# A change to a kernel

A Trainium2 kernel in Tile for eight cores. Each change is traced through the code before it is run; then its result is given, and at the end why.

## The inputs

From the reference program:

~~~python
kernel_name = 'mk_prb_d2_jaxref_r8_932597'
~~~

The reference program's inputs, by name, type and shape, before any split over the cores:

~~~text
L0_attn_x: bfloat16 [2, 1024, 512]
L0_attn_Wq: bfloat16 [512, 512]
L0_attn_bq: bfloat16 [512]
L0_attn_Wk: bfloat16 [512, 16]
L0_attn_bk: bfloat16 [16]
L0_attn_Wv: bfloat16 [512, 16]
L0_attn_bv: bfloat16 [16]
L0_attn_Wo: bfloat16 [512, 512]
L0_attn_bo: bfloat16 [512]
L0_ffn_w_gate_up: bfloat16 [2752, 512]
L0_ffn_w_down: bfloat16 [512, 1376]
L1_attn_Wq: bfloat16 [512, 512]
L1_attn_Wk: bfloat16 [512, 128]
L1_attn_Wv: bfloat16 [512, 128]
L1_attn_Wo: bfloat16 [512, 512]
L1_ffn_W_base: bfloat16 [512, 512]
L1_ffn_b_base: bfloat16 [512]
L1_ffn_W_router: bfloat16 [8, 512]
L1_ffn_lora_A: bfloat16 [8, 16, 512]
L1_ffn_lora_B: bfloat16 [8, 512, 16]
~~~

## The kernel

This version passes the check below. Parts that the changes do not touch are left out, as marked.

~~~python
import numpy as np
from concourse import bass, mybir
BF = mybir.dt.bfloat16
F32 = mybir.dt.float32
U32 = mybir.dt.uint32
ACT = mybir.ActivationFunctionType
OP = mybir.AluOpType
EPS = 1e-5
WGU = 4 * 344
WMI = 4 * 81
WDN = 12 * 64
WLB = 64
WTOT = WGU + WMI + WDN + WLB
OM = WGU
OD = WGU + WMI
OL = WGU + WMI + WDN
KV0 = 256 + 34
KV1 = 128 + 136
def input_shard_spec():
    s = ("core_a", "core_b", "hbm")
    return {
        "L0_ffn_w_gate_up": (s, None),
        "L0_ffn_w_down": (s, None),
        "L1_ffn_W_base": (s, None),
        "L1_ffn_W_router": (s, None),
        "L1_ffn_lora_A": (s, None, None),
        "L1_ffn_lora_B": (None, s, None),
    }
def _rope_tables():
    inv = 1.0 / 10000.0 ** (np.arange(0, 16, 2, dtype=np.float32) / np.float32(16))
    ang = np.arange(1024, dtype=np.float32)[:, None] * inv[None, :].astype(np.float32)
    cos, sin = np.cos(ang).astype(np.float32), np.sin(ang).astype(np.float32)
    r = np.arange(128)
    pair = (r % 16) // 2
    c = cos[:, pair].T
    s = sin[:, pair].T * np.where(r % 2 == 0, 1.0, -1.0)[:, None]
    both = np.stack([c, s]).astype(np.float32)
    return np.ascontiguousarray(both.reshape(2, 128, 8, 128).transpose(2, 1, 0, 3))
def _perm():
    p = np.zeros((128, 128), np.float32)
    r = np.arange(128)
    p[r, r ^ 1] = 1.0
    return p
def _fallback_tables():
    q = 128.0 * np.arange(8, dtype=np.float32)[:, None, None] + np.arange(128, dtype=np.float32)[None, :, None]
    rel = q - 128.0 * np.arange(8, dtype=np.float32)[None, None, :]
    return np.ascontiguousarray(rel), np.tile(np.arange(128, dtype=np.float32), (128, 1))
def _core_table():
    t = np.zeros((8, 128, 8), np.float32)
    r = np.arange(128)
    for pid in range(8):
        j = pid % 4
        for k in range(1, 4):
            t[pid, :, k - 1] = 1.0 if (j + k) % 4 > j else 0.0
            t[pid, :, k + 2] = 1.0 - t[pid, 0, k - 1]
        t[pid, :, 6] = (r // 16) % 2 == 0
        t[pid, :, 7] = (r // 16) % 2 == 1
    return t
def kernel(tc, ins, outs):
# ... lines 60 to 64 left out
    with ExitStack() as es:
        pool = es.enter_context(tc.sbuf_pool(name="main", bufs=1))
        work = es.enter_context(tc.sbuf_pool(name="work", bufs=2))
# ... lines 68 to 72 left out
        def T(name, shape, dt=BF):
            return pool.tile(list(shape), dt, name=name)
# ... lines 75 to 94 left out
        sems = cc.sems
        def bcast(k, dst, src):
            cc.remote_dma_broadcast_einops(dst, src, remote_sem=sems[k], repeat="R p f -> S p R f")
            cc.wait_inc(sems[k], 16, acquire=[dst])
        ps = nc.sync.partition_id()
        offB = nc.sync.snap((ps + (ps & 4)) * 128)
# ... lines 101 to 109 left out
        wps = psS3.tile([128, 1536], F32, name="s3")
# ... lines 111 to 113 left out
        for c in range(2):
            nc.sync.dma_start(out=xs[c][:], in_=x[bass.ds(offs[c], 128), :])
        def ld(name, shape, src, eng=None, dt=BF):
            t = T(name, shape, dt)
            (eng or nc.sync).dma_start(out=t[:], in_=src)
            return t
        def row(name, src, n, eng=None):
            return ld(name, [128, n], src[:].unsqueeze(0).to_broadcast([128, n]), eng)
        wk = ld("wk", [128, 4, 16], ins["L0_attn_Wk"][:].rearrange("(k p) n -> p k n", p=128), nc.scalar)
# ... lines 123 to 146 left out
        wo1 = T("wo1", [128, 4, 512])
# ... lines 148 to 172 left out
        ident = T("ident", [128, 128])
# ... lines 174 to 199 left out
        kv1s = [T("kv1sB", [128, KV1]), T("kv1sA", [128, KV1])]
        for c in range(2):
            nc.gpsimd.memset(kv1s[c][:, 128:264], 1.0)
        def misc(shape, dt=F32):
            return psM.tile(shape, dt, name="misc")
        def ln_stats(src):
            st = work.tile([128, 6], F32, name="bnst")
            nc.vector.bn_stats(st[:], src)
            mv = work.tile([128, 2], F32, name="bnmv")
            nc.vector.bn_aggr(mv[:], st[:])
            ve = work.tile([128, 1], F32, name="bnve")
            nc.vector.tensor_scalar(out=ve[:], in0=mv[:, 1:2], scalar1=EPS, scalar2=None, op0=OP.add)
            rs = work.tile([128, 1], F32, name="bnrs")
            nc.gpsimd.tensor_tensor(out=rs[:], in0=ve[:], in1=mhalf[:], op=OP.pow)
            return mv, rs
        def ln_apply(src, mr):
            xn = work.tile([128, 512], BF, name="xn")
            nc.vector.tensor_scalar(
                out=xn[:], in0=src, scalar1=mr[0][:, 0:1], scalar2=mr[1][:, 0:1], op0=OP.subtract, op1=OP.mult
            )
            return xn
        def ln_T(xn, tp):
            for k in range(4):
                nc.tensor.transpose(tp[:, k, :], xn[:, 128 * k : 128 * k + 128], ident[:])
        xnT = T("xnT", [128, 4, 2, 128])
        Q0 = [T("Q0B", [128, 2, 4, 128]), T("Q0A", [128, 2, 4, 128])]
        kvp = psA.tile([128, 512], F32, name="acc")
        def k0():
            xa = [xnT[:, k].rearrange("p c n -> p (c n)") for k in range(4)]
            for k in range(4):
                nc.tensor.matmul(kvp[:, 0:256], lhsT=wkr[:, k], rhs=xa[k], start=(k == 0), stop=False)
            nc.tensor.matmul(kvp[:, 0:256], lhsT=bkr[:], rhs=inv[:], start=False, stop=True)
# ... lines 232 to 245 left out
        def q0_mm(c, qp, ct, o=0):
            for k in range(4):
                nc.tensor.matmul(qp[:, ct - o, :], lhsT=wq[:, k, 128 * ct : 128 * ct + 128], rhs=xnT[:, k, c], start=(k == 0), stop=False)
            nc.tensor.matmul(qp[:, ct - o, :], lhsT=bq[:, 128 * ct : 128 * ct + 128], rhs=inv[:, 0:128], start=False, stop=True)
        def q0_ev(c, qp):
            for a in range(2):
                nc.vector.tensor_scalar(
                    out=Q0[c][:, a], in0=qp[:], scalar1=ctab[:, 6 + a : 7 + a], scalar2=None, op0=OP.mult
                )
# ... lines 255 to 260 left out
        gps = [psS3.tile([128, 688], BF, name="s3"), psS2.tile([128, 688], BF, name="s2")]
        def wt_gu(kk):
            tp = gps[kk][:].rearrange("p (a b) -> p a b", a=2)
            for kl in range(2):
                k = 2 * kk + kl
                for t, sz in ((0, 128), (1, 128), (2, 88)):
                    nc.tensor.transpose(
                        tp[:, kl, 128 * t : 128 * t + sz], st_gu[0:sz, t, 128 * k : 128 * k + 128], ident[0:sz, 0:sz]
                    )
            nc.scalar.activation(wsend[:, 688 * kk : 688 * kk + 688], gps[kk][:], ACT.Copy)
        def wt_m():
            tp = misc([128, 4, 82], BF)
            for k in range(4):
                nc.tensor.transpose(tp[:, k, 0:81], st_m[:, 128 * k : 128 * k + 128], ident[0:81, 0:81])
            nc.vector.tensor_copy(wsendm[:, 0:WMI].rearrange("p (k c) -> p k c", k=4), tp[:, :, 0:81])
# ... lines 276 to 291 left out
        def wt_lb():
            tp = misc([128, 64], BF)
            nc.tensor.transpose(tp[:], st_lb[:].rearrange("p e r -> p (e r)"), ident[0:64, 0:64])
            nc.vector.tensor_copy(wsendm[:, WMI : WMI + WLB], tp[:])
            bcast(9, every_m[:], wsendm[:])
# ... lines 297 to 321 left out
        def gu_w(R, t, sz, k):
            if k == 0:
                return every_g0[:, R, 128 * t : 128 * t + sz]
            return every_g1[:, R, 344 * (k - 1) + 128 * t : 344 * (k - 1) + 128 * t + sz]
        def mi_w(k, c0, c1):
            return every_m[:, :, 81 * k + c0 : 81 * k + c1]
        hT = T("hT", [128, 12, 2, 128])
        def ffn_tile(idx):
# ... lines 330 to 332 left out
            def mm(u):
                fp = misc([128, 256])
                for k in range(4):
                    nc.tensor.matmul(
                        fp[0:sz], lhsT=gu_w(R + 4 * u, t, sz, k), rhs=xnT[:, k].rearrange("p c n -> p (c n)"),
                        start=(k == 0), stop=(k == 3),
                    )
                return fp
            def p0():
                g = mm(0)
                th = work.tile([128, 256], F32, name="th")
                nc.scalar.activation(th[0:sz], g[0:sz], ACT.Tanh, scale=0.5)
                box["g"], box["th"] = g, th
            def p1():
                g, th = box["g"], box["th"]
                t1 = work.tile([128, 256], F32, name="t1")
                nc.vector.scalar_tensor_tensor(out=t1[0:sz], in0=th[0:sz], scalar=1.0, in1=g[0:sz], op0=OP.add, op1=OP.mult)
                u = mm(1)
                nc.vector.tensor_tensor(out=hT[0:sz, idx].rearrange("p c n -> p (c n)"), in0=t1[0:sz], in1=u[0:sz], op=OP.mult)
            return [p0, p1]
        okt = T("okt", [128, 12, 16], F32)
        nc.gpsimd.memset(okt[:], 1.0)
        nphase = [0]
        class Stream:
            def __init__(self):
                self.q = []
                self.cols = 0
                self.slot = 0
                self.lag = []
                self.fill = []
                self.ncap = 0
                self.warm = {}
                self.warm2 = {}
                self.late_ends = False
                self.pre = None
            def cap(self):
                return 1536 if self.ncap % 2 == 0 else 1024
            def tile(self):
                if self.pre is None:
                    if self.cap() == 1536:
                        self.pre = psS3.tile([128, 1536], F32, name="s3")
                    else:
                        self.pre = psS2.tile([128, 1024], F32, name="s2")
                return self.pre
            def prewarm(self, k):
                t = self.tile()
                for _ in range(k):
                    nc.tensor.matmul(t[:, 0:512], lhsT=inv[:, 0:128], rhs=warm[:], start=True, stop=True)
            def add(self, u):
                self.q.append(u)
                self.cols += u["cols"]
                if self.cols >= self.cap():
                    self.emit()
            def emit(self):
                if not self.q:
                    return
                us, n, cap = self.q, self.cols, self.cap()
                self.q, self.cols = [], 0
                s = self.tile()
                self.pre = None
                self.ncap += 1
                for _ in range(self.warm.get(self.slot, 0)):
                    nc.tensor.matmul(s[:, 0:512], lhsT=inv[:, 0:128], rhs=warm[:], start=True, stop=True)
                o = 0
                for u in us:
                    i = u["i"]
                    nc.tensor.matmul(
                        s[:, o : o + u["cols"]], lhsT=u["k"]()[32 * i : 32 * i + 32, :], rhs=u["q"]()[32 * i : 32 * i + 32],
                        start=(o % 512 == 0), stop=True, tile_position=(32 * i, 0), skip_group_check=True,
                    )
                    u["o"] = o
                    o += u["cols"]
                o = 0
                while o < len(us):
                    if us[o].get("mask"):
                        e = o
                        while e < len(us) and us[e].get("mask") and us[e]["o"] // 512 == us[o]["o"] // 512:
                            e += 1
                        a0, a1 = us[o]["o"], us[e - 1]["o"] + us[e - 1]["cols"]
                        nc.tensor.matmul(
                            s[:, a0:a1], lhsT=ident[:], rhs=tri[:, 0 : a1 - a0], start=False, stop=True, skip_group_check=True
                        )
                        o = e
                    else:
                        o += 1
                p = ppool.tile([128, 1536], BF, name="p")
                nc.scalar.activation(p[:, 0:n], s[:, 0:n], ACT.Exp, scale=0.25)
                self.lag.append((us, p))
                if len(self.lag) > 2:
                    self.flush()
                self.run_fill()
                if self.warm2.get(self.slot, 0):
                    d = misc([128, 512])
                for _ in range(self.warm2.get(self.slot, 0)):
                    nc.tensor.matmul(d[:], lhsT=inv[:, 0:128], rhs=warm[:], start=True, stop=True)
                self.slot += 1
            def later(self, k, f):
                self.fill.append((self.slot + k, f))
            def run_fill(self):
                self.fill.sort(key=lambda e: e[0])
                while self.fill and self.fill[0][0] <= self.slot:
                    self.fill.pop(0)[1]()
# ... lines 435 to 452 left out
            def finish(self, u):
                for acc, dst, v in u["av"]:
                    for (lft, fn) in list(acc["ends"]):
                        if acc["left"] <= lft:
                            acc["ends"].remove((lft, fn))
                            fn(acc.get())
            def drain(self):
                self.emit()
                while self.lag:
                    self.flush()
                    self.slot += 1
                    self.run_fill()
                while self.fill:
                    self.fill.pop(0)[1]()
        class Acc(dict):
            def __init__(self, left):
                super().__init__(left=left, first=True, ends=[], t=None)
            def get(self):
                if self["t"] is None:
                    self["t"] = psA.tile([128, 16, 17], F32, name="acc")
                return self["t"]
        def dst_h(t, h):
            return t[:, h, :]
        def dst_a(t, h):
            return t[:, 2 * h + 1, :]
        def dst_2(t, h):
            return t[:].rearrange("p h d -> p (h d)")[:, 34 * h : 34 * h + 34]
        st = Stream()
        def normalize(acc, dst, ni, ncol):
            nh = ni * ncol
            r = work.tile([128, 16], F32, name="rden")
            nc.vector.reciprocal(r[:, 0:nh], acc[:, :, 16])
            nc.vector.tensor_tensor(
                out=dst, in0=acc[:, :, 0:16].rearrange("p (i c) d -> p i c d", c=ncol),
                in1=r[:, 0:nh].rearrange("p (i c) -> p i c", c=ncol).unsqueeze(3).to_broadcast([128, ni, ncol, 16]), op=OP.mult,
            )
            nc.vector.tensor_tensor(out=okt[:, nphase[0], 0:nh], in0=acc[:, :, 16], in1=r[:, 0:nh], op=OP.max)
            nphase[0] += 1
        def acc_out(t):
            u = work.tile([128, 16, 17], F32, name="accS")
            nc.vector.tensor_copy(u[:], t[:])
            return u
        kvl0 = T("kvl0", [128, 3, KV0])
        def recv_kv0(t):
            nc.vector.tensor_copy(kvl0[:, t - 1, :], every_kv0[:, bass.ds(partner[t], 1), :].rearrange("p o f -> p (o f)"))
        o0 = [T("o0B", [128, 512]), T("o0A", [128, 512])]
        def phase0(c, a, on_end):
            acc = Acc(32)
            def end(t):
                if (c, a) != (1, 1):
                    t = acc_out(t)
                normalize(t, o0[c][:, 256 * a : 256 * a + 256].rearrange("p (c i d) -> p i c d", c=4, i=4), 4, 4)
                on_end(c, a)
# ... lines 506 to 519 left out
        Q1 = T("Q1", [128, 2, 2, 4, 128])
# ... lines 521 to 523 left out
        def prep_w1():
            nc.gpsimd.tensor_tensor(out=x1[0][:], in0=xs[0][:], in1=bo[:], op=OP.add)
            nc.gpsimd.tensor_copy(perm[:], permf[:])
            vq = wq1r[:].rearrange("p k (g c d) -> p k c g d", g=8, c=4)
            for k in range(4):
                for ct in range(4):
                    nc.gpsimd.tensor_copy(wq1[:, k, ct].rearrange("p (g d) -> p g d", g=8), vq[:, k, ct])
        def z_begin(c):
            zt[c] = misc([128, 512])
            if c == 1:
                nc.tensor.matmul(zt[c][:], lhsT=ident[:], rhs=xs[c][:], start=True, stop=False)
                nc.tensor.matmul(zt[c][:], lhsT=inv[:, 0:128], rhs=bo[:], start=False, stop=False)
        def z_down(c, k0_, k1_):
            for k in range(k0_, k1_):
                sz = 88 if k % 3 == 2 else 128
                nc.tensor.matmul(
                    zt[c][:], lhsT=hT[0:sz, k, c], rhs=every_d[0:sz, :, 64 * k : 64 * k + 64],
                    start=(c == 0 and k == 0), stop=False,
                )
        oTs = {}
        def z_T(c, a):
            tp = misc([128, 2, 128], BF)
            for k in range(2):
                nc.tensor.transpose(tp[:, k, :], o0[c][:, 256 * a + 128 * k : 256 * a + 128 * k + 128], ident[:])
            if (c, a) not in oTs:
                oTs[c, a] = T(f"oT{c}{a}", [128, 2, 128])
            nc.vector.tensor_copy(oTs[c, a][:], tp[:])
        def z_wo(c, a):
            for k in range(2):
                nc.tensor.matmul(zt[c][:], lhsT=oTs[c, a][:, k], rhs=wo0[:, 2 * a + k], start=False, stop=(a == 1 and k == 1))
        xn1 = {}
        mrs = {}
        def post0_ln0(c):
            if c == 0:
                nc.vector.tensor_tensor(out=x1[c][:], in0=zt[c][:], in1=x1[c][:], op=OP.add)
            mrs[c] = ln_stats(x1[c][:] if c == 0 else zt[c][:])
            if c == 1:
                nc.scalar.activation(x1[c][:], zt[c][:], ACT.Copy)
        def post0_ln1(c):
            xn1[c] = ln_apply(x1[c][:], mrs[c])
        def post0_T(c):
            tp = misc([128, 4, 128], BF)
            ln_T(xn1[c], tp)
            nc.vector.tensor_copy(xn1T[:, :, c, :], tp[:])
        def rope_begin(pa, c, n, name):
            ab = []
            for t in range(2):
                u = work.tile([128, n, 128], BF, name=f"rp{t}{name}")
                nc.vector.tensor_tensor(out=u[:], in0=pa, in1=rope[c][:, t : t + 1, :].to_broadcast([128, n, 128]), op=OP.mult)
                ab.append(u)
            return ab
        def rope_end(ab, rt):
            nc.tensor.matmul(rt, lhsT=ident[:], rhs=ab[0][:], start=True, stop=False, skip_group_check=True)
            nc.tensor.matmul(rt, lhsT=perm[:], rhs=ab[1][:], start=False, stop=True, skip_group_check=True)
            return rt
        bx = {}
        def post0_k(c):
            kp = misc([128, 2, 128])
            for k in range(4):
                nc.tensor.matmul(kp[:, 0, :], lhsT=wk1[:, k], rhs=xn1T[:, k, c], start=(k == 0), stop=(k == 3))
            bx["k", c] = rope_begin(kp[:, 0:1, :], c, 1, "k"), kp[:, 0:1, :]
            bx["v", c] = kp
        def post0_v(c):
            kp = bx["v", c]
            for k in range(4):
                nc.tensor.matmul(kp[:, 1, :], lhsT=xn1T[:, k, c], rhs=wv1[:, k], start=(k == 0), stop=(k == 3), skip_group_check=True)
            nc.vector.tensor_copy(
                kv1s[c][:, 128:264].rearrange("p (g d) -> p g d", d=17)[:, :, 0:16], kp[:, 1].rearrange("p (g d) -> p g d", d=16)
            )
        def post0_kv0(c):
            post0_k(c)
            post0_v(c)
        def post0_kv1(c, send=True):
            rt = rope_end(*bx["k", c])
            if c == 1:
                nc.scalar.activation(kv1s[c][:, 0:128].unsqueeze(1), rt, ACT.Copy)
            else:
                nc.vector.tensor_copy(kv1s[c][:, 0:128].unsqueeze(1), rt)
            if send:
                bcast(2 + c, every_kv1[:, c], kv1s[c][:])
        def post0_q0(c, h):
            qp = misc([128, 2, 128])
            for cl in range(2):
                for k in range(4):
                    nc.tensor.matmul(qp[:, cl, :], lhsT=wq1[:, k, 2 * h + cl], rhs=xn1T[:, k, c], start=(k == 0), stop=(k == 3))
            bx["q", c, h] = rope_begin(qp[:], c, 2, f"q{h}"), qp[:]
        def post0_q1(c, h, act=False, aa=(0, 1)):
            rt = bx["q", c, h][1]
            if aa[0] == 0:
                rope_end(*bx["q", c, h])
            for a in aa:
                dst = Q1[:, c, a, 2 * h : 2 * h + 2]
                if act:
                    nc.scalar.activation(dst, rt, ACT.Copy, scale=ctab[:, 6 + a : 7 + a])
                else:
                    nc.vector.tensor_scalar(out=dst, in0=rt, scalar1=ctab[:, 6 + a : 7 + a], scalar2=None, op0=OP.mult)
        def post0_x1(c):
            nc.gpsimd.tensor_tensor(out=x1[c][:], in0=x1[c][:], in1=bb[:], op=OP.add)
        loraA = T("loraA", [128, 4, 8, 16])
        def prep_lora():
            for k in range(4):
                nc.gpsimd.tensor_copy(loraA[:, k], mi_w(k, 64, 80))
        def ffn1(c):
            bxf = {}
            def s0():
                lp = misc([128, 8])
                for k in range(4):
                    nc.tensor.matmul(lp[:], lhsT=xn1T[:, k, c], rhs=mi_w(k, 80, 81).rearrange("p r o -> p (r o)"), start=(k == 0), stop=(k == 3))
                lg = work.tile([128, 8], F32, name="lg")
                nc.vector.tensor_copy(lg[:], lp[:])
                m8 = work.tile([128, 8], F32, name="m8")
                i8 = work.tile([128, 8], U32, name="i8")
                nc.vector.max_with_indices(m8[:], i8[:], lg[:])
                fi = work.tile([128, 2], F32, name="fi")
                nc.vector.tensor_copy(fi[:], i8[:, 0:2])
                dl = work.tile([128, 1], F32, name="dl")
                nc.vector.tensor_tensor(out=dl[:], in0=m8[:, 1:2], in1=m8[:, 0:1], op=OP.subtract)
                bxf["fi"], bxf["dl"] = fi, dl
            def s1():
                fi = bxf["fi"]
                ee = work.tile([128, 1], F32, name="ee")
                nc.scalar.activation(ee[:], bxf["dl"][:], ACT.Exp)
                den = work.tile([128, 1], F32, name="den")
                nc.vector.tensor_scalar(out=den[:], in0=ee[:], scalar1=1.0, scalar2=0.5, op0=OP.add, op1=OP.mult)
                w0 = work.tile([128, 1], F32, name="w0")
                nc.vector.reciprocal(w0[:], den[:])
                w1 = work.tile([128, 1], F32, name="w1")
                nc.vector.tensor_tensor(out=w1[:], in0=w0[:], in1=ee[:], op=OP.mult)
                s0_ = work.tile([128, 8], F32, name="s0")
                nc.vector.tensor_scalar(out=s0_[:], in0=iota8[:], scalar1=fi[:, 0:1], scalar2=w0[:, 0:1], op0=OP.is_equal, op1=OP.mult)
                s1_ = work.tile([128, 8], F32, name="s1")
                nc.vector.tensor_scalar(out=s1_[:], in0=iota8[:], scalar1=fi[:, 1:2], scalar2=w1[:, 0:1], op0=OP.is_equal, op1=OP.mult)
                we = work.tile([128, 8], BF, name="we")
                nc.vector.tensor_tensor(out=we[:], in0=s0_[:], in1=s1_[:], op=OP.add)
                wr = work.tile([128, 8, 16], BF, name="wr")
                nc.vector.tensor_copy(wr[:], we[:].unsqueeze(2).to_broadcast([128, 8, 16]))
                bxf["wr"] = wr
            def s2():
                hp = misc([128, 2, 128])
                nc.tensor.matmul(hp[:, 0, :], lhsT=bxf["wr"][:].rearrange("p e r -> p (e r)"), rhs=ident[:], start=True, stop=True)
                for k in range(4):
                    nc.tensor.matmul(hp[:, 1, :], lhsT=loraA[:, k].rearrange("p e r -> p (e r)"), rhs=xn1T[:, k, c], start=(k == 0), stop=(k == 3))
                wT = work.tile([128, 128], F32, name="wT")
                nc.vector.tensor_copy(wT[:], hp[:, 0, :])
                hs = work.tile([128, 128], BF, name="hs")
                nc.vector.tensor_tensor(out=hs[:], in0=hp[:, 1, :], in1=wT[:], op=OP.mult)
                bxf["hs"] = hs
            def s3(k0_, k1_):
                if k0_ == 0:
                    bxf["z"] = misc([128, 512])
                z = bxf["z"]
                for k in range(k0_, k1_):
                    nc.tensor.matmul(z[:], lhsT=xn1T[:, k, c], rhs=mi_w(k, 0, 64), start=(k == 0), stop=False)
                if k1_ == 4:
                    nc.tensor.matmul(z[:], lhsT=bxf["hs"][:], rhs=every_m[:, :, WMI : WMI + WLB], start=False, stop=True)
                    nc.vector.tensor_tensor(out=x1[c][:], in0=z[:], in1=x1[c][:], op=OP.add)
            return [s0, s1, s2, lambda: s3(0, 2), lambda: s3(2, 4)]
        KVP = T("KVP", [128, 3, KV1])
        KS = T("KS", [128, 3, 128])
        VS = T("VS", [128, 3, 8, 2, 17])
        QS = T("QS", [128, 3, 2, 4, 128])
        ev1 = every_kv1[:].rearrange("p c r f -> p (c r) f")
        def recv_cross(t):
            src = every_kv1[:, 0][:, bass.ds(partner[t], 1), :].rearrange("p o f -> p (o f)")
            nc.vector.tensor_copy(KVP[:, t - 1], src)
        def recv_sel(t):
            src = ev1[:, bass.ds(isel[t], 1), :].rearrange("p o f -> p (o f)")
            nc.vector.tensor_copy(KS[:, t - 1], src[:, 0:128])
            for a in range(2):
                m = ctab[:, t - 1 : t] if a else ctab[:, t + 2 : t + 3]
                nc.vector.tensor_scalar(out=VS[:, t - 1, :, a], in0=src[:, 128:264].rearrange("p (g d) -> p g d", d=17), scalar1=m, scalar2=None, op0=OP.mult)
        def recv_q(t, a, h):
            nc.vector.tensor_copy(
                QS[:, t - 1, a, 2 * h : 2 * h + 2].rearrange("p c n -> p (c n)"),
                Q1[:, bass.ds(qsel[t], 1), a, 2 * h : 2 * h + 2].rearrange("p o c n -> p (o c n)"),
            )
        def vg(t):
            return lambda i, a: t[:, 17 * (2 * i + a) : 17 * (2 * i + a) + 17]
        O1 = T("O1", [128, 2, 4, 128])
        o1 = [O1[:, 0], O1[:, 1]]
        pB = T("pB", [128, 2, 16, 17], F32)
        dq = []
        def diagB(a):
            acc = Acc(4)
            if a == 0:
                acc["ends"].append((0, lambda t: nc.scalar.activation(pB[:, a], t[:], ACT.Copy)))
            else:
                acc["ends"].append((0, lambda t: nc.vector.tensor_copy(pB[:, a], t[:])))
            for i in range(4):
                dq.append({
                    "i": i, "a": a, "cols": 512, "h": 4 * i, "mask": True,
                    "k": lambda: kv1s[0][:, 0:128], "q": lambda: Q1[:, 0, a].rearrange("p c n -> p (c n)"),
                    "av": [(acc, dst_h, vg(kv1s[0][:, 128:264]))],
                })
        def job(kind, t=0):
            if kind == "diagA":
                return kv1s[1][:, 0:128], Q1[:, 1], dst_a, vg(kv1s[1][:, 128:264]), True
            if kind == "own":
                return kv1s[0][:, 0:128], Q1[:, 1], dst_a, vg(kv1s[0][:, 128:264]), False
            if kind == "cross":
                return KVP[:, t - 1, 0:128], Q1[:, 1], dst_a, vg(KVP[:, t - 1, 128:264]), False
            return KS[:, t - 1], QS[:, t - 1], dst_2, lambda i, a: VS[:, t - 1, 2 * i + a].rearrange("p s d -> p (s d)"), False
        okf = T("okf", [128, 12, 16])
        ok9 = T("ok9", [128, 9], F32)
        okr = T("okr", [128, 1], F32)
        def flag_early():
            nc.vector.tensor_scalar(out=okf[:], in0=okt[:], scalar1=1.0e20, scalar2=None, op0=OP.is_le)
            nc.vector.tensor_reduce(out=ok9[:, 8:9], in_=okf[:], op=OP.min, axis=mybir.AxisListType.XY)
        def flip(ap, d):
            dims = [list(v) for v in ap.ap]
            off = ap.offset + dims[d][0] * (dims[d][1] - 1)
            dims[d][0] = -dims[d][0]
            return bass.AP(tensor=ap.tensor, offset=off, ap=dims)
        def flag_late(dst):
            nc.vector.tensor_scalar(out=ok9[:, 0:8], in0=okt[:, 11, 0:8], scalar1=1.0e20, scalar2=None, op0=OP.is_le)
            nc.vector.tensor_reduce(out=okr[:], in_=ok9[:], op=OP.min, axis=mybir.AxisListType.X)
            nc.vector.tensor_copy(dst, okr[:].to_broadcast([128, 2]))
        def phase1(ph, order, on_end):
            a, ch = ph // 2, ph % 2
            jobs = [job(*o) for o in order]
            total = 4 * len(jobs)
            acc = Acc(total)
            seq = [j[2] is dst_2 for pr in range(0, len(jobs), 2) for _ in range(4) for j in jobs[pr : pr + 2]]
            lastB = max(n for n, v in enumerate(seq) if v) + 1
            pBv = pB[:, a].rearrange("p (i c) d -> p i c d", c=4)[:, :, 2 * ch : 2 * ch + 2, :]
            def sec(t, s_):
                return t[:].rearrange("p (h s) d -> p h s d", s=2)[:, :, s_]
            def addB(out, t):
                nc.vector.tensor_tensor(
                    out=out.rearrange("p (i c) d -> p i c d", c=2), in0=sec(t, 0).rearrange("p (i c) d -> p i c d", c=2), in1=pBv, op=OP.add
                )
            def fin(t):
                t = acc_out(t)
                addB(sec(t, 0), t)
                r = work.tile([128, 16], F32, name="rden")
                nc.vector.reciprocal(r[:], t[:, :, 16])
                for s_ in range(2):
                    nc.vector.tensor_tensor(
                        out=O1[:, s_, ph].rearrange("p (h d) -> p h d", d=16), in0=sec(t, s_)[:, :, 0:16],
                        in1=r[:].rearrange("p (h s) -> p h s", s=2)[:, :, s_].unsqueeze(2).to_broadcast([128, 8, 16]), op=OP.mult,
                    )
                nc.vector.tensor_tensor(out=okt[:, nphase[0]], in0=t[:, :, 16], in1=r[:], op=OP.max)
                nphase[0] += 1
                on_end(2, ph)
            def finB(t):
                u = work.tile([128, 8, 17], F32, name="accB")
                addB(u[:], t)
                normalize(u[:], o1[0][:, ph].rearrange("p (i c d) -> p i c d", i=4, c=2), 4, 2)
                flag_early()
                on_end(0, ph)
            def finA(t):
                nphase[0] = 11
                normalize(sec(t, 1), o1[1][:, ph].rearrange("p (i c d) -> p i c d", i=4, c=2), 4, 2)
                on_end(1, ph)
            acc["ends"] += [(0, fin)] if ph < 3 else [(total - lastB, finB), (0, finA)]
            for pr in range(0, len(jobs), 2):
                for i in range(4):
                    for ks, q, dst, v, diag in jobs[pr : pr + 2]:
                        st.add({
                            "i": i, "a": a, "cols": 256, "h": 2 * i, "mask": diag,
                            "k": lambda ks=ks: ks, "q": lambda q=q: q[:, a, 2 * ch : 2 * ch + 2].rearrange("p c n -> p (c n)"),
                            "av": [(acc, dst, v)],
                        })
            st.emit()
        O1T = T("O1T", [128, 2, 4, 128])
        o1T = [O1T[:, 0], O1T[:, 1]]
        ov = out[:].rearrange("b (k p) n -> b k p n", p=128)
        def o1_T(c, ph):
            tp = misc([128, 128], BF)
            nc.tensor.transpose(tp[:], o1[c][:, ph], ident[:])
            nc.vector.tensor_copy(o1T[c][:, ph], tp[:])
        def o1_T2(ph):
            tp = misc([128, 2, 128], BF)
            for c in range(2):
                nc.tensor.transpose(tp[:, c], o1[c][:, ph], ident[:])
            nc.vector.tensor_copy(O1T[:, :, ph], tp[:])
        zl = [None, None]
        def z1_pre(c):
            zl[c] = misc([128, 512])
            for ph in range(3):
                nc.tensor.matmul(
                    zl[c][:], lhsT=o1T[c][:, ph], rhs=wo1[:, ph], start=(ph == 0), stop=False, skip_group_check=True,
                )
        def post1(c):
            z = zl[c]
            if c == 0:
                nc.tensor.matmul(z[:], lhsT=o1T[c][:, 3], rhs=wo1[:, 3], start=False, stop=True, skip_group_check=True)
                y = work.tile([128, 512], BF, name="yB")
                nc.vector.tensor_tensor(out=y[:], in0=z[:], in1=x1[c][:], op=OP.add)
                bcast(4, every_yB[:], y[:])
                for b in range(2):
                    nc.sync.dma_start(out=ov[b, 0:4].rearrange("k p n -> p k n"), in_=every_yB[:, 4 * b : 4 * b + 4])
                return
            for h in range(2):
                n0, n1 = 256 * h, 256 * h + 256
                nc.tensor.matmul(z[:, n0:n1], lhsT=o1T[c][:, 3], rhs=wo1[:, 3, n0:n1], start=False, stop=(h == 1), skip_group_check=True)
            ys = [work.tile([128, 258], BF, name="yA") for _ in range(2)]
            flag_late(ys[1][:, 256:258])
            for h in range(2):
                n0, n1 = 256 * h, 256 * h + 256
                nc.vector.tensor_tensor(out=ys[h][:, 0:256], in0=z[:, n0:n1], in1=x1[c][:, n0:n1], op=OP.add)
                bcast(5 + h, every_yA[h][:], ys[h][:, 0 : 256 + 2 * h])
            for h in range(2):
                n0, n1 = 256 * h, 256 * h + 256
                for b in range(2):
                    dst = ov[b, 4:8][:, :, n0:n1].rearrange("k p n -> p k n")
                    eng = nc.sync if b == 0 else nc.scalar
                    eng.dma_start(out=flip(dst, 1), in_=every_yA[h][:, 4 * b : 4 * b + 4, 0:256])
        badi = T("badi", [1, 1], mybir.dt.int32)
        def any_bad():
            nc.vector.tensor_reduce(out=okr[:], in_=every_yA[1][:, :, 256], op=OP.min, axis=mybir.AxisListType.X)
            cnt = misc([1, 1])
            nc.tensor.matmul(cnt[:], lhsT=okr[:], rhs=mhalf[:], start=True, stop=True)
            nc.vector.tensor_scalar(out=badi[:], in0=cnt[:], scalar1=-63.75, scalar2=None, op0=OP.is_ge)
            return nc.values_load(badi[0:1, 0:1], min_val=0, max_val=1)
        def safe_head(i, q, kk, vv, mask, dst, first, last, flip):
            s = psS3.tile([128, 1536], F32, name="s3") if flip else psS2.tile([128, 1024], F32, name="s2")
            for h in range(2):
                sl = slice(512 * h, 512 * h + 512)
                nc.tensor.matmul(s[:, sl], lhsT=q[32 * i : 32 * i + 32], rhs=kk(h, i), start=True, stop=True, tile_position=(32 * i, 0))
                if mask is not None:
                    nc.tensor.matmul(s[:, sl], lhsT=ident[:], rhs=mask[:, sl], start=False, stop=True, skip_group_check=True)
            mx = work.tile([128, 1], F32, name="bnve")
            nc.vector.tensor_reduce(out=mx[:], in_=s[:, 0:1024], op=OP.max, axis=mybir.AxisListType.X)
            nm = work.tile([128, 1], F32, name="bnrs")
            nc.vector.tensor_scalar(out=nm[:], in0=mx[:], scalar1=-0.25, scalar2=None, op0=OP.mult)
            p = ppool.tile([128, 1536], BF, name="p")
            nc.scalar.activation(p[:, 0:1024], s[:, 0:1024], ACT.Exp, scale=0.25, bias=nm[:])
            tp = misc([128, 8, 128], BF)
            for m in range(8):
                nc.tensor.transpose(tp[:, m], p[:, 128 * m : 128 * m + 128], ident[:])
            pt = ppool.tile([128, 1536], BF, name="p")
            nc.vector.tensor_copy(pt[:, 0:1024].rearrange("p (m n) -> p m n", n=128), tp[:])
            for m in range(8):
                nc.tensor.matmul(
                    dst, lhsT=pt[:, 128 * m : 128 * m + 128], rhs=vv(m), start=(first and m == 0), stop=(last and m == 7),
                    skip_group_check=True,
                )
        def safe_norm(t, dst, c0, c1):
            v = t[:].rearrange("p (i c) d -> p i c d", c=4)[:, :, c0:c1]
            n = c1 - c0
            r = work.tile([128, 16], F32, name="rden")
            rv = r[:, 0 : 4 * n].rearrange("p (i c) -> p i c", c=n)
            nc.vector.reciprocal(rv, v[:, :, :, 16])
            nc.vector.tensor_tensor(
                out=dst, in0=v[:, :, :, 0:16], in1=rv.unsqueeze(3).to_broadcast([128, 4, n, 16]), op=OP.mult
            )
        def rerun():
            sx = nc.dram_tensor("safe_x1", (16, 128, 512), F32)
            sn = nc.dram_tensor("safe_xn", (16, 128, 512), BF)
            sq = nc.dram_tensor("safe_q", (16, 128, 1024), BF)
            sk = nc.dram_tensor("safe_kv", (16, 128, KV1), BF)
            def row2(ap):
                return ap.rearrange("o p f -> p (o f)")
            kb0 = wsend[:, 0 : 4 * KV0].rearrange("p (t f) -> p t f", f=KV0)
            kb1 = hT[:].rearrange("p a b c -> p (a b c)")[:, 0 : 8 * KV1].rearrange("p (t f) -> p t f", f=KV1)
            mask = wsend[:, 0:1024]
            def tiles_of(r):
                return [r + (r & 4), (r & 4) * 2 + 7 - (r & 3)]
            with tc.For_i(0, 8, 1) as r:
# ... lines 884 to 894 left out
                for c in range(2):
# ... lines 896 to 899 left out
                    for a in range(2):
                        t = psA.tile([128, 16, 17], F32, name="acc")
# ... lines 902 to 935 left out
            with tc.For_i(0, 8, 1) as r:
# ... lines 937 to 943 left out
                for c in range(2):
                    rel = work.tile([128, 8], F32, name="lg")
# ... lines 946 to 951 left out
                    for a in range(2):
                        t = psA.tile([128, 16, 17], F32, name="acc")
# ... lines 954 to 969 left out
                    y = work.tile([128, 512], BF, name="yB")
                    nc.vector.tensor_tensor(out=y[:], in0=z[:], in1=x1[c][:], op=OP.add)
                    nc.sync.dma_start(out=ob[bass.ds(tl[c] * 128, 128), :], in_=y[:])
        def at(n, f):
            st.fill.append((n, f))
        def seq(n, fs, step=1):
            for m, f in enumerate(fs):
                at(n + m * step, f)
# ... lines 978 to 981 left out
        def q0A(h):
            if h == 0:
                qbox["q"] = misc([128, 4, 128])
            q0_mm(1, qbox["q"], 2 * h)
            q0_mm(1, qbox["q"], 2 * h + 1)
            if h == 1:
                q0_ev(1, qbox["q"])
# ... lines 989 to 992 left out
        for idx in range(12):
            seq(F0 + 2 * idx, ffn_tile(idx))
        at(14, prep_w1)
        at(26, prep_lora)
# ... lines 997 to 1008 left out
        at(Z0 + 11, lambda: post0_kv0(0))
        at(Z0 + 12, lambda: post0_q0(0, 0))
        at(Z0 + 13, lambda: post0_kv1(0))
        at(Z0 + 14, lambda: post0_q1(0, 0))
        at(Z0 + 14, lambda: post0_q0(0, 1))
        at(Z0 + 16, lambda: post0_q1(0, 1))
        at(Z0 + 15, lambda: z_begin(1))
        for r in range(6):
# ... lines 1017 to 1021 left out
        def on_end0(c, a):
            pass
# ... lines 1024 to 1035 left out
        for u in dq[0:3]:
            st.add(u)
        z_T(1, 1)
        st.prewarm(2)
        z_wo(1, 1)
        post0_ln0(1)
        for u in dq[3:5]:
            st.add(u)
        for u in dq[5:8]:
            st.add(u)
        post0_ln1(1)
        post0_T(1)
        st.prewarm(2)
        post0_q0(1, 0)
        post0_k(1)
        us, p = st.lag.pop(0)
        st.lag = [(us[:1], p), (us[1:], p)] + st.lag
        post0_q1(1, 0, True, (0,))
        st.flush()
        post0_v(1)
        post0_kv1(1)
        post0_x1(1)
        def on_end1(c, ph):
            if ph < 3:
                st.later(2, lambda: o1_T2(ph))
            elif c == 0:
                st.later(1, lambda: o1_T(0, 3))
                st.later(1, lambda: z1_pre(0))
                st.later(1, lambda: post1(0))
                st.later(2, lambda: z1_pre(1))
            else:
                while st.fill:
                    st.fill.pop(0)[1]()
                o1_T(1, 3)
                post1(1)
        base = st.slot
        for t in range(1, 4):
            at(base + 1, lambda t=t: recv_q(t, 0, 0))
            at(base + 6, lambda t=t: recv_q(t, 0, 1))
            at(base + 8, lambda t=t: recv_q(t, 1, 0))
            at(base + 9, lambda t=t: recv_q(t, 1, 1))
        at(base, lambda: post0_q1(1, 0, False, (1,)))
        at(base + 1, lambda: post0_q0(1, 1))
        at(base + 3, lambda: post0_q1(1, 1))
        for t in range(1, 4):
            at(base + 2, lambda t=t: recv_sel(t))
        for n0, c in ((base + 4, 0), (base + 12, 1)):
            for dn, f in zip((0, 1, 4, 5, 6), ffn1(c)):
                at(n0 + dn, f)
        A1 = [("own",)] + [("cross", t) for t in (1, 2, 3)]
        V1 = [("var", t) for t in (1, 2, 3)]
        for n in range(base, base + 25):
            st.warm2[n] = 1 + (n - base + st.ncap + 1) % 2
        for n in (base + 9, base + 10, base + 17, base + 18):
            st.warm2[n] = 0
        for n in range(base, base + 5):
            st.warm2[n] = 2
        st.warm2[base + 1] = 1
        st.warm[base + 25] = st.warm[base + 26] = 1
        for ph in range(3):
            phase1(ph, A1 + [("diagA",)] + V1, on_end1)
        st.late_ends = True
        phase1(3, V1 + A1 + [("diagA",)], on_end1)
        st.drain()
        with tc.If(any_bad() != 0):
            rerun()
~~~

## The check

Each version is built for the chip and then run in the instruction-level simulator with its race detector on. The run must end, and the outputs must be finite and agree with the reference within bounds. A version can fail by a data race, a semaphore race, a deadlock, NaN or inf, wrong values, a read of memory that it has not written, or a refusal by the build. The simulator fills memory that was never written with NaN and refuses most reads of bytes that still belong to an earlier tile. Tile gives a tile its slot at its first write; tiles of one tag take their slots in the order in which the code first writes them, while other ready work may be reordered; a deadlock over slots is found when the kernel is built.

## Change 1, to the kernel above

~~~diff
--- before.py
+++ after.py
@@ -717,74 +717,100 @@
                 })
         def job(kind, t=0):
             if kind == "diagA":
-                return kv1s[1][:, 0:128], Q1[:, 1], dst_a, vg(kv1s[1][:, 128:264]), True
+                return kv1s[1][:, 0:128], Q1[:, 1], dst_h, vg(kv1s[1][:, 128:264]), True
             if kind == "own":
-                return kv1s[0][:, 0:128], Q1[:, 1], dst_a, vg(kv1s[0][:, 128:264]), False
+                return kv1s[0][:, 0:128], Q1[:, 1], dst_h, vg(kv1s[0][:, 128:264]), False
             if kind == "cross":
-                return KVP[:, t - 1, 0:128], Q1[:, 1], dst_a, vg(KVP[:, t - 1, 128:264]), False
+                return KVP[:, t - 1, 0:128], Q1[:, 1], dst_h, vg(KVP[:, t - 1, 128:264]), False
             return KS[:, t - 1], QS[:, t - 1], dst_2, lambda i, a: VS[:, t - 1, 2 * i + a].rearrange("p s d -> p (s d)"), False
         okf = T("okf", [128, 12, 16])
-        ok9 = T("ok9", [128, 9], F32)
+        ok9 = T("ok9", [128, 17], F32)
+        pA = T("pA", [128, 2, 16, 17], F32)
         okr = T("okr", [128, 1], F32)
         def flag_early():
             nc.vector.tensor_scalar(out=okf[:], in0=okt[:], scalar1=1.0e20, scalar2=None, op0=OP.is_le)
-            nc.vector.tensor_reduce(out=ok9[:, 8:9], in_=okf[:], op=OP.min, axis=mybir.AxisListType.XY)
+            nc.vector.tensor_reduce(out=ok9[:, 16:17], in_=okf[:], op=OP.min, axis=mybir.AxisListType.XY)
         def flip(ap, d):
             dims = [list(v) for v in ap.ap]
             off = ap.offset + dims[d][0] * (dims[d][1] - 1)
             dims[d][0] = -dims[d][0]
             return bass.AP(tensor=ap.tensor, offset=off, ap=dims)
         def flag_late(dst):
-            nc.vector.tensor_scalar(out=ok9[:, 0:8], in0=okt[:, 11, 0:8], scalar1=1.0e20, scalar2=None, op0=OP.is_le)
+            nc.vector.tensor_scalar(out=ok9[:, 0:16], in0=okt[:, 11, :], scalar1=1.0e20, scalar2=None, op0=OP.is_le)
             nc.vector.tensor_reduce(out=okr[:], in_=ok9[:], op=OP.min, axis=mybir.AxisListType.X)
             nc.vector.tensor_copy(dst, okr[:].to_broadcast([128, 2]))
-        def phase1(ph, order, on_end):
-            a, ch = ph // 2, ph % 2
-            jobs = [job(*o) for o in order]
-            total = 4 * len(jobs)
-            acc = Acc(total)
-            seq = [j[2] is dst_2 for pr in range(0, len(jobs), 2) for _ in range(4) for j in jobs[pr : pr + 2]]
-            lastB = max(n for n, v in enumerate(seq) if v) + 1
-            pBv = pB[:, a].rearrange("p (i c) d -> p i c d", c=4)[:, :, 2 * ch : 2 * ch + 2, :]
-            def sec(t, s_):
-                return t[:].rearrange("p (h s) d -> p h s d", s=2)[:, :, s_]
-            def addB(out, t):
-                nc.vector.tensor_tensor(
-                    out=out.rearrange("p (i c) d -> p i c d", c=2), in0=sec(t, 0).rearrange("p (i c) d -> p i c d", c=2), in1=pBv, op=OP.add
-                )
+        def unit(j, a, i, ch, acc):
+            ks, q, dst, v, diag = j
+            n = 4 if ch is None else 2
+            c0 = 0 if ch is None else 2 * ch
+            return {
+                "i": i, "a": a, "cols": 128 * n, "h": 4 * i + c0 if dst is dst_h else 2 * i, "mask": diag,
+                "k": lambda: ks, "q": lambda: q[:, a, c0 : c0 + n].rearrange("p c n -> p (c n)"), "av": [(acc, dst, v)],
+            }
+        def quarter(t, ch):
+            return t.rearrange("p (i c) d -> p i c d", c=4)[:, :, 2 * ch : 2 * ch + 2]
+        def put(ph, s_, src, r, c=2):
+            nc.vector.tensor_tensor(
+                out=O1[:, s_, ph].rearrange("p (i c d) -> p i c d", i=4, c=2), in0=src[:, :, :, 0:16],
+                in1=r.unsqueeze(3).to_broadcast([128, 4, 2, 16]), op=OP.mult,
+            )
+        def passA(a, on_end):
+            jobs = [job(*o) for o in (("cross", 1), ("cross", 2), ("cross", 3), ("diagA",))]
+            if a == 0:
+                acc = Acc(32)
+                acc["ends"].append((0, lambda t: nc.vector.tensor_copy(pA[:, 0], t[:])))
+                for ch in range(2):
+                    for pr in (0, 2):
+                        for i in range(4):
+                            for j in jobs[pr : pr + 2]:
+                                st.add(unit(j, 0, i, ch, acc))
+                return
+            acc = Acc(16)
+            def fin(t):
+                u = work.tile([128, 16, 17], F32, name="accS")
+                nc.vector.tensor_tensor(out=u[:], in0=t[:], in1=pA[:, 1], op=OP.add)
+                r = work.tile([128, 16], F32, name="rden")
+                nc.vector.reciprocal(r[:], u[:, :, 16])
+                rv = r[:].rearrange("p (i c) -> p i c", c=4)
+                for ch in range(2):
+                    put(2 + ch, 1, quarter(u[:], ch), rv[:, :, 2 * ch : 2 * ch + 2])
+                nc.vector.tensor_tensor(out=okt[:, 11], in0=u[:, :, 16], in1=r[:], op=OP.max)
+                on_end()
+            acc["ends"].append((0, fin))
+            for n in (3, 0, 1, 2):
+                for i in range(4):
+                    st.add(unit(jobs[n], 1, i, None, acc))
+            st.emit()
+        def passV(a, ch, on_end):
+            ph = 2 * a + ch
+            acc = Acc(16)
             def fin(t):
                 t = acc_out(t)
-                addB(sec(t, 0), t)
+                sec = [t[:].rearrange("p (i c s) d -> p i c s d", c=2, s=2)[:, :, :, s_] for s_ in range(2)]
+                nc.vector.tensor_tensor(out=sec[0], in0=sec[0], in1=quarter(pB[:, a], ch), op=OP.add)
+                if a == 0:
+                    nc.vector.tensor_tensor(out=sec[1], in0=sec[1], in1=quarter(pA[:, 0], ch), op=OP.add)
+                else:
+                    nc.gpsimd.tensor_copy(quarter(pA[:, 1], ch), sec[1])
                 r = work.tile([128, 16], F32, name="rden")
                 nc.vector.reciprocal(r[:], t[:, :, 16])
-                for s_ in range(2):
-                    nc.vector.tensor_tensor(
-                        out=O1[:, s_, ph].rearrange("p (h d) -> p h d", d=16), in0=sec(t, s_)[:, :, 0:16],
-                        in1=r[:].rearrange("p (h s) -> p h s", s=2)[:, :, s_].unsqueeze(2).to_broadcast([128, 8, 16]), op=OP.mult,
-                    )
-                nc.vector.tensor_tensor(out=okt[:, nphase[0]], in0=t[:, :, 16], in1=r[:], op=OP.max)
+                rv = r[:].rearrange("p (i c s) -> p i c s", c=2, s=2)
+                for s_ in range(2 - a):
+                    put(ph, s_, sec[s_], rv[:, :, :, s_])
+                if a == 0:
+                    nc.vector.tensor_tensor(out=okt[:, nphase[0]], in0=t[:, :, 16], in1=r[:], op=OP.max)
+                else:
+                    tv, rr = (v.rearrange("p (h s) -> p h s", s=2)[:, :, 0] for v in (t[:, :, 16], r[:]))
+                    nc.vector.tensor_tensor(out=okt[:, nphase[0], 0:8], in0=tv, in1=rr, op=OP.max)
                 nphase[0] += 1
-                on_end(2, ph)
-            def finB(t):
-                u = work.tile([128, 8, 17], F32, name="accB")
-                addB(u[:], t)
-                normalize(u[:], o1[0][:, ph].rearrange("p (i c d) -> p i c d", i=4, c=2), 4, 2)
-                flag_early()
-                on_end(0, ph)
-            def finA(t):
-                nphase[0] = 11
-                normalize(sec(t, 1), o1[1][:, ph].rearrange("p (i c d) -> p i c d", i=4, c=2), 4, 2)
-                on_end(1, ph)
-            acc["ends"] += [(0, fin)] if ph < 3 else [(total - lastB, finB), (0, finA)]
-            for pr in range(0, len(jobs), 2):
+                on_end(a, ch)
+            acc["ends"].append((0, fin))
+            own = job("own")
+            jobs = [job("var", t) for t in (1, 2, 3)] + [own[:2] + (dst_a,) + own[3:]]
+            for pr in (0, 2):
                 for i in range(4):
-                    for ks, q, dst, v, diag in jobs[pr : pr + 2]:
-                        st.add({
-                            "i": i, "a": a, "cols": 256, "h": 2 * i, "mask": diag,
-                            "k": lambda ks=ks: ks, "q": lambda q=q: q[:, a, 2 * ch : 2 * ch + 2].rearrange("p c n -> p (c n)"),
-                            "av": [(acc, dst, v)],
-                        })
-            st.emit()
+                    for j in jobs[pr : pr + 2]:
+                        st.add(unit(j, a, i, ch, acc))
         O1T = T("O1T", [128, 2, 4, 128])
         o1T = [O1T[:, 0], O1T[:, 1]]
         ov = out[:].rearrange("b (k p) n -> b k p n", p=128)
@@ -798,9 +824,9 @@
                 nc.tensor.transpose(tp[:, c], o1[c][:, ph], ident[:])
             nc.vector.tensor_copy(O1T[:, :, ph], tp[:])
         zl = [None, None]
-        def z1_pre(c):
+        def z1_pre(c, n=3):
             zl[c] = misc([128, 512])
-            for ph in range(3):
+            for ph in range(n):
                 nc.tensor.matmul(
                     zl[c][:], lhsT=o1T[c][:, ph], rhs=wo1[:, ph], start=(ph == 0), stop=False, skip_group_check=True,
                 )
@@ -816,7 +842,10 @@
                 return
             for h in range(2):
                 n0, n1 = 256 * h, 256 * h + 256
-                nc.tensor.matmul(z[:, n0:n1], lhsT=o1T[c][:, 3], rhs=wo1[:, 3, n0:n1], start=False, stop=(h == 1), skip_group_check=True)
+                for ph in (2, 3):
+                    nc.tensor.matmul(
+                        z[:, n0:n1], lhsT=o1T[c][:, ph], rhs=wo1[:, ph, n0:n1], start=False, stop=(h == 1 and ph == 3), skip_group_check=True
+                    )
             ys = [work.tile([128, 258], BF, name="yA") for _ in range(2)]
             flag_late(ys[1][:, 256:258])
             for h in range(2):
@@ -1055,35 +1084,40 @@
         post0_v(1)
         post0_kv1(1)
         post0_x1(1)
-        def on_end1(c, ph):
-            if ph < 3:
+        def on_endV(a, ch):
+            ph = 2 * a + ch
+            if a == 0:
                 st.later(2, lambda: o1_T2(ph))
-            elif c == 0:
-                st.later(1, lambda: o1_T(0, 3))
-                st.later(1, lambda: z1_pre(0))
-                st.later(1, lambda: post1(0))
-                st.later(2, lambda: z1_pre(1))
-            else:
-                while st.fill:
-                    st.fill.pop(0)[1]()
-                o1_T(1, 3)
-                post1(1)
+                return
+            if ch == 1:
+                flag_early()
+            st.later(2, lambda: o1_T(0, ph))
+            if ch == 1:
+                st.later(2, lambda: z1_pre(0))
+                st.later(2, lambda: post1(0))
+                st.later(4, lambda: z1_pre(1, 2))
+        def on_endA():
+            while st.fill:
+                st.fill.pop(0)[1]()
+            tp = misc([128, 2, 128], BF)
+            for k in range(2):
+                nc.tensor.transpose(tp[:, k], o1[1][:, 2 + k], ident[:])
+            nc.vector.tensor_copy(O1T[:, 1, 2:4], tp[:])
+            post1(1)
         base = st.slot
         for t in range(1, 4):
-            at(base + 1, lambda t=t: recv_q(t, 0, 0))
-            at(base + 6, lambda t=t: recv_q(t, 0, 1))
+            at(base + 3, lambda t=t: recv_q(t, 0, 0))
+            at(base + 5, lambda t=t: recv_q(t, 0, 1))
             at(base + 8, lambda t=t: recv_q(t, 1, 0))
             at(base + 9, lambda t=t: recv_q(t, 1, 1))
         at(base, lambda: post0_q1(1, 0, False, (1,)))
-        at(base + 1, lambda: post0_q0(1, 1))
-        at(base + 3, lambda: post0_q1(1, 1))
+        at(base, lambda: post0_q0(1, 1))
+        at(base + 1, lambda: post0_q1(1, 1))
         for t in range(1, 4):
             at(base + 2, lambda t=t: recv_sel(t))
         for n0, c in ((base + 4, 0), (base + 12, 1)):
             for dn, f in zip((0, 1, 4, 5, 6), ffn1(c)):
                 at(n0 + dn, f)
-        A1 = [("own",)] + [("cross", t) for t in (1, 2, 3)]
-        V1 = [("var", t) for t in (1, 2, 3)]
         for n in range(base, base + 25):
             st.warm2[n] = 1 + (n - base + st.ncap + 1) % 2
         for n in (base + 9, base + 10, base + 17, base + 18):
@@ -1092,10 +1126,11 @@
             st.warm2[n] = 2
         st.warm2[base + 1] = 1
         st.warm[base + 25] = st.warm[base + 26] = 1
-        for ph in range(3):
-            phase1(ph, A1 + [("diagA",)] + V1, on_end1)
-        st.late_ends = True
-        phase1(3, V1 + A1 + [("diagA",)], on_end1)
+        passA(0, None)
+        for a in range(2):
+            for ch in range(2):
+                passV(a, ch, on_endV)
+        passA(1, on_endA)
         st.drain()
         with tc.If(any_bad() != 0):
             rerun()
~~~

### Trace

1. Diff in order.
 - `job`: diagA, own and cross switch from `dst_a` to `dst_h`.
 - `ok9` grows from 9 to 17 columns; `pA` [128,2,16,17] F32 is new; `flag_early` writes column 16, `flag_late` columns 0:16.
 - `phase1` becomes `unit`, `quarter`, `put`, `passA`, `passV`. Tags touched: `acc`, `accS`, `rden`; `accB` is gone.
 - `z1_pre` takes `n`; `post1(1)` multiplies by ph 2 and 3.
 - `on_end1` becomes `on_endV` and `on_endA`; `recv_q`, `post0_q0(1,1)` and `post0_q1(1,1)` move.
 - The call order is passA(0), four passV, passA(1); `late_ends` is no longer set.

2. Scores: does the packing still fit PSUM? `dq` is added as 3, 2 and 3 units of 512 columns, matching caps 1536, 1024, 1536. With an empty queue before it, the next cap is 1024 at slot `base`. passA(0) adds 2·2·4·2 = 32 units of 256 columns, and each passV adds 16, so 96 in all, with no emit between passes. Emits take 4, 6, 4, 6: cumulative 4, 10, 14, 20, 24, 30, 34 (base+6), 40, 44, 50 (base+9), 54, 60, 64 (base+12), 70, 74, 80 (base+15), 84, 90, 94 (base+18). Two units, 512 columns, stay queued at cap 1536. passA(1) adds two units of 512: 512+512+512 = 1536, emitted at base+19. Then 2, 3, 2, 3, 2 through base+24, and the last two at base+25 by `st.emit()`. Nothing overflows and no 512-column matmul crosses a bank.

3. Row tiles sharing a bank: the Trainium skill's PSUM page says TensorE writes from different row tiles of one tiling mode into one bank × quadrant collide. Units are added for each `i` as `for j in jobs[pr : pr + 2]`, two of 256 columns with one `i`, and every pass has an even count, so each 512-column bank holds one row tile. A passA(1) unit fills a bank alone. No mixture arises.

4. Mask: in passA(0) diagA is the second of its pair, at columns 256:512 of a bank. The score matmul there has `start=(o % 512 == 0)` False; the bank's first unit cleared the bits, so it overwrites and sets them, and the mask matmul adds `tri[:, 0:256]`. passA(1) uses `tri[:, 0:512]`, the width diagB uses. The mask lands on diagA alone.

5. Accumulator layout: passA with `ch` gives `h = 4*i + c0`, two columns; `dst_h` then covers heads 4i+2ch+{0,1}, 16 in all over both `ch`. passA(1) covers 4i..4i+3. passV: `dst_2` writes 34 columns at h = 2i+c, and own through `dst_a` writes row 2h+1, the s=1 half. `(i c s)` in `fin` matches. Counts: `Acc(32)` against 32 units, `Acc(16)` against 4·4 and 2·4·2. All meet zero exactly.

6. Does the sum of parts equal the old one? Old section 1 held own, cross, diagA and var s=1; section 0 held var s=0 plus pB. For a=0, `sec[1]` holds own and var, and adds `pA[:, 0]`, which is cross and diagA. For a=1, `pA[:, 1]` keeps own and var, and passA(1) adds cross and diagA. The reciprocal of the partial s=1 denominators for a=1 is unused, and `okt` takes s=0 only. The value is the same.

7. Who writes `pA` before its reads? passA(0)'s last units sit in slot base+6, flushed in base+8's emit; passV(0,0) ends in base+9, flushed at base+11. `pA[:, 1]` is filled by both a=1 passes (`nc.gpsimd.tensor_copy`, SBUF to SBUF, legal) by the base+21 flush; passA(1) ends in the drain. Each quarter is written before it is read.

8. Two passes in one slot: base+6, base+9 and base+19 mix accumulators. `flush` is left out, so its use of `late_ends` cannot be read. `finish` tests each accumulator's own `left`, and Tile holds the next `acc` tile until the earlier one's copy has run; that copy needs only earlier work. No cycle shows.

9. Moved inputs. passA(0) reads `Q1[:, 1, 0, 0:2]`, written before `base`. Its ch=1 units first appear in slot base+3; `post0_q1(1, 1)` runs in base+1's fill, with `post0_q0(1, 1)` at base. At base the stable sort runs `post0_q1(1,0,...)` first, ending the old `misc` tile before the new one. `QS` for a=0 is written at base+3 and base+5, read from base+6 and base+9; for a=1 at base+8 and base+9, read from base+13 and base+16. `KS` and `VS` come at base+2. `KVP` for cross 2 is now read at `base` instead of base+1; the calls of `recv_cross` are in unprinted lines. Cross 1 was already read at `base`, so the printed lines give no fault, only a residual doubt about cross 2.

10. Operands: `put` uses SBUF sources, four dims each, output [128,4,2,16], with `r.unsqueeze(3)` broadcast to match. passA(1)'s `fin` takes one PSUM input and one SBUF input, allowed by the PSUM page. `pA` adds 2176 bytes, less the dropped `accB` pair of 1088; growth is small.

11. Flags: assuming phase0's four `normalize` calls, `nphase` starts at 4, passV uses 4 to 7, and index 11 is written by passA(1). `flag_early` runs in the last passV end, when row 11 still holds the memset 1.0, and writes `ok9[:, 16:17]`; `flag_late` writes 0:16. All 17 columns are written before the reduce.

12. Tail: passV(1,0) ends in slot base+15, flushed at base+17, so `o1_T(0,2)` runs at base+19. passV(1,1) is flushed at base+21; at base+23 come `o1_T(0,3)`, `z1_pre(0)`, `post1(0)` in list order. `z1_pre(1, 2)` runs at base+25 using ph 0 and 1, transposed at base+13 and base+16. The drain then flushes base+24 and base+25, and `on_endA` writes `O1T[:, 1, 2:4]` before `post1(1)` adds ph 2 and 3 with `start=False` onto columns whose bits z1_pre set. Held `misc` tiles: `zl[1]` and one transpose, as many as the earlier code held at once (`zt` and `tp`). The order holds.

13. Forecast: no certain fault was found. The riskiest new access is the `acc` turnover inside one slot, closed by Tile's release of the old tile after its copy; second is cross 2's earlier read, resting on unprinted calls. A pass is expected.

Verdict before the run: it passes the check (chance of passing: 80 in 100).

### Result

The version passed the check.

## Why change 1 passed

A near version read memory that it had not written, or went out of bounds:

~~~text
concourse.bass_interp.WorkerFailure: Worker process crashed during simulation: 1 (exit code 1), 2 (exit code 1), 3 (exit code 1), 4 (exit code 1), 5 (exit code 1), 6 (exit code 1), 8 (exit code 1)
Worker 1 raised RuntimeError: Attempt to read data for sbuf tensor Q1_337 (id: 74) accessed memory that's uninitialized
(The other workers' errors are in this exception's `raised`, and on stderr.)
~~~

From that version to this one:

~~~diff
--- before.py
+++ after.py
@@ -1112,6 +1112,6 @@
             at(base + 9, lambda t=t: recv_q(t, 1, 1))
         at(base, lambda: post0_q1(1, 0, False, (1,)))
-        at(base + 1, lambda: post0_q0(1, 1))
-        at(base + 3, lambda: post0_q1(1, 1))
+        at(base, lambda: post0_q0(1, 1))
+        at(base + 1, lambda: post0_q1(1, 1))
         for t in range(1, 4):
             at(base + 2, lambda t=t: recv_sel(t))
~~~

The change could most easily have broken at the query operand of passA(0), which reads `Q1[:, 1]` in both column halves within four slots. The old order ran all 32 units of `phase1(0, …)` on half 0, and its closing `st.emit()` sent the last two alone at base+6, so `ch` = 1 first came at unit 33, slot base+7. The new loop `for ch in range(2)` reaches it at unit 17. Slots take 4, 6, 4, 6 units from `base`, so units 15 to 20 go out at base+3.

`emit` issues the score matmuls before `self.run_fill()`, so a fill at base+3 comes too late for them. The near version differs only in having `post0_q0(1, 1)` at base+1 and `post0_q1(1, 1)` at base+3. Its `Q1[:, 1, 0, 2:4]` was therefore written after units 17 to 20 had been issued. The message says an uninitialized part of `Q1_337` was read; it names no instruction, but in the printed code only those matmuls read that half before the base+3 fill.

The passing version runs `post0_q0(1, 1)` at `base` and `at(base + 1, lambda: post0_q1(1, 1))`, two slots before the first use. The deciding rule comes from the code (emission before fill) and the message: Tile can order a read only behind a write already issued. In the earlier passing kernel the base+3 fill was safe because the first printed readers of that half were the `recv_q(t, 0, 1)` fills at base+6, and its first score matmuls came at base+7.

On a chip. No chip run of this version is shown, and a pass in the simulator leaves that open.

The trace in hindsight. Step 9 decided it: "Its ch=1 units first appear in slot base+3", against `post0_q1(1, 1)` in base+1's fill. That is exactly the pair the near version breaks. The recount agrees: 20 units by base+3, 34 by base+6, 94 by base+18, `pA` 2176 bytes. The result settles, for the simulator, the earlier read of `KVP` for cross 2 (step 9), whose `recv_cross` calls are left out. It also settles the turnover of `acc` tiles with `flush` and `late_ends` unread (step 8) and the `misc` tile count (step 12). It does not settle the assumed `nphase` start of 4 (step 11): rows of `okt` that no pass writes keep the 1.0 of their memset, so another start could pass too. Those four rested on left-out lines or a guess. Step 13 ranked the `acc` turnover as riskiest, though the margin in step 9 was the one that a near version lost."}

To carry over. When a reordering of units in this stream makes a half of a buffer needed earlier, find the slot of its first reader and check that its writer's fill is in an earlier slot, since `emit` issues the matmuls before that slot's fills.
